# A change to a kernel

A Trainium2 kernel in raw Bass. Each change is traced through the code before it is run; then its result is given, and at the end why.

## The inputs

The reference program's inputs, by name, type and shape:

~~~text
L0_attn_hidden_states: float32 [8, 256, 256]
L0_attn_wq: float32 [256, 2048]
L0_attn_wk: float32 [256, 512]
L0_attn_wv: float32 [256, 512]
L0_attn_wo: float32 [2048, 256]
L0_attn_query_scale: float32 [128]
L0_attn_key_scale: float32 [128]
L0_ffn_Wg: float32 [8, 256, 256]
L0_ffn_Wu: float32 [8, 256, 256]
L0_ffn_Wd: float32 [8, 256, 256]
L0_ffn_Ga: float32 [2, 256, 64]
L0_ffn_Gb: float32 [2, 64, 256]
L0_ffn_Ua: float32 [2, 256, 64]
L0_ffn_Ub: float32 [2, 64, 256]
L0_ffn_Da: float32 [2, 256, 64]
L0_ffn_Db: float32 [2, 64, 256]
L0_ffn_Wr: float32 [256, 8]
L0_ffn_temperature: float32 [1]
L0_c: float32 [8, 256]
L0_wmod: float32 [256, 1536]
~~~

## The kernel

This version passes the check below. Parts that the changes do not touch are left out, as marked.

~~~python
from contextlib import ExitStack
import numpy as np
import concourse.bass as bass
from concourse import mybir
F32 = mybir.dt.float32
F32R = mybir.dt.float32r
ALU = mybir.AluOpType
ACT = mybir.ActivationFunctionType
AX_X = mybir.AxisListType.X
P = 128
B, S, E = 8, 256, 256
H, KV, D = 16, 4, 128
# ... lines 13 to 15 left out
NE, F, R, NL = 8, 256, 64, 2
TT = S // P
KT = E // P
NT = B * TT
SLOTS = H // 2
QKV = (2 * KV + H) * D
CHUNK = 512
CHUNKS = QKV // CHUNK
CENTER = 1.0 / np.e
LOWER, UPPER = 0.5 - float(np.log(4.0 / 3.0)), 0.5
SCALE = 1.0 / float(np.sqrt(D)) / CAP
ORDER = (NL, NL + 1, *range(NL), *range(NL + 2, NE))
LOW = {e: n for e, n in enumerate(ORDER) if n < NL}
# ... lines 29 to 47 stand in the diff
FIRST_OF = {e: min(m for m, tile in enumerate(TILES) if tile[0] == e) for e in range(NE)}
LAST_OF = {e: max(m for m, tile in enumerate(TILES) if tile[0] == e) for e in range(NE)}
SLOT_UP = {59: [0], 60: [1], 61: [2], 62: [3], 63: [4], 64: [5, 6], 65: [7]}
# ... lines 51 to 63 stand in the diff
EXPERT_STEPS = {FIRST_OF[e] - 2: [(e, 0), (e, 1), (e, 2)] for e in range(3, NE)}
EXPERT_STEPS |= {FIRST_OF[2] - 2: [(2, 0), (2, 1)], FIRST_OF[2] - 1: [(2, 2)]}
# ... lines 66 to 83 stand in the diff
def second(s, place):
# ... lines 85 to 92 stand in the diff
        here += [("h2", second(s, 6))] if second(s, 6) is not None else []
        here += [("l", second(s, 7))] if second(s, 7) is not None else []
        for key in here:
            order.append((key, 0 if s > SHARED else (order[-1][1] + 1) % 2))
    return order + [(("h2", B - 1), 0), (("l", B - 1), 0)]
TURN_LIST = turn_list()
TURN = {key: n for n, (key, bank) in enumerate(TURN_LIST)}
def bank_of(key):
    return TURN_LIST[TURN[key]][1]
# ... lines 102 to 113 left out
def build(nc, a, out):
    ctx = ExitStack()
    at = [-(-nc.sbuf_base // 32) * 32]
    def place(name, shape, dt, offset):
        return nc.alloc_sbuf_tensor_at(name, shape, dt, offset=offset)
    def sb(name, shape, dt=F32):
        offset = at[0]
        at[0] += -(-4 * int(np.prod(shape[1:])) // 32) * 32
        return place(name, shape, dt, offset)
    def ps(name, shape):
        return ctx.enter_context(nc.psum_tensor(name, shape, F32))
    def sem(name):
        return ctx.enter_context(nc.semaphore(name))
    with ctx:
        x_all = sb("x_all", [P, NT, E])
        modc = sb("modc", [P, B, 8])
        ident = sb("ident", [P, P])
        powers = sb("powers", [P, 18])
# ... lines 132 to 141 left out
        kcol = sb("kcol", [P, 1])
# ... lines 143 to 145 left out
        first = sb("first", [P, 4, TT])
        veps, rstd, minus, shift = (first[:, n, :] for n in range(4))
        shift2 = sb("shift2", [P, NT])
        ssq = sb("ssq", [P, 2, 4])
        root = sb("root", [P, 2, 4])
# ... lines 151 to 156 stand in the diff
        scT = sb("scT", [P, KT, B])
        wo_at = at[0]
        wo_hi = sb("wo_hi", [P, H, E], F32R)
        wo_lo = sb("wo_lo", [P, H, E], F32R)
        k_at = [0, 0]
        kT_hi, kT_lo, vaug = [None, None], [None, None], [None, None]
# ... lines 163 to 168 left out
        qT_hi, qT_lo = [None, None], [None, None]
# ... lines 170 to 172 left out
        probs_at = at[0]
# ... lines 174 to 183 left out
        prod = sb("prod", [P, 2, 2, 4, D])
        rows_at = at[0]
        rows = sb("rows", [P, RING, 4, D])
        sq_at = at[0]
        sq = sb("sq", [P, 2, 4, D])
# ... lines 189 to 191 left out
        cs = sb("cs", [P, TT, 2, D])
        at[0] += 4 * 2 * E
        raw_at = at[0]
        raw_e = sb("raw_e", [P, 2, 6, F])
# ... lines 196 to 201 stand in the diff
        h2f += [place("h2f6", [P, KT, S], F32, w_at + 4 * BLOCK + HALF), place("h2f7", [P, KT, S], F32, probs_at)]
        h2_hi = [place(f"h2_hi{n}", [P, KT, 2 * S], F32R, w_at + n * BLOCK) for n in range(4)]
        h2_lo = [place(f"h2_lo{n}", [P, KT, 2 * S], F32R, w_at + (CHUNKS + n) * BLOCK) for n in range(4)]
# ... lines 205 to 218 left out
        def raw_w(c):
            kind, n = LOADS[c]
            return raw_p[:, n] if kind == "w" else raw_o[:, n % RAW_RING]
        wmod_sb = x_all[:, TT:TT + 6 * KT, :].rearrange("p (k j) e -> p k (j e)", k=KT)
        grow, gabs, gsgn, gfin = (spare[0:B, n, :] for n in range(4))
        gates_dram = nc.dram_tensor("gate_rows_dram", (B, 2 * E), F32, kind="Internal").ap()
        ps_proj = ps("ps_proj", [P, 2, 512])
        ps_turn = ps("ps_turn", [P, 2, 512])
# ... lines 227 to 233 left out
        raw_in = [sem(f"raw_in{n}") for n in range(len(LOADS))]
        expert_in = [sem("expert_in0"), sem("expert_in1")]
        wmod_in = [sem("wmod_first"), sem("wmod_rest")]
# ... lines 237 to 239 left out
        cs_in = sem("cs_in")
# ... lines 241 to 252 left out
        prologue_done = sem("prologue_done")
        w_first = sem("w_first")
        w_hi_done = sem("w_hi_done")
        w_lo_done = sem("w_lo_done")
# ... lines 257 to 261 left out
        h_mod = sem("h_mod")
# ... lines 263 to 268 stand in the diff
        root_ready = sem("root_ready")
        eps_added = sem("eps_added")
        rnorm_ready = sem("rnorm_ready")
        rot_sum = sem("rot_sum")
        rows_ready = sem("rows_ready")
        rope_turned = sem("rope_turned")
        v_ready = sem("v_ready")
        k_hi = sem("k_hi")
        k_split = sem("k_split")
        q_hi = sem("q_hi")
        q_split = sem("q_split")
# ... lines 280 to 329 left out
        @block.sync
# ... lines 331 to 352 stand in the diff
            def gate(b):
                sp.dma_start(gates_a[:, b % 2, :], gates_dram[b, 0:E].unsqueeze(0).broadcast_to([P, E])).then_inc(gates_in[b % 2], 16)
            def expert(e):
                sp.dma_start(raw_e[:, e % 2], a["we"][:, e]).then_inc(expert_in[e % 2], 16)
# ... lines 357 to 384 left out
        def _(pe):
# ... lines 386 to 389 left out
            def modulation_columns(dst, blocks):
                for j, block_of in enumerate(blocks):
                    for et in range(KT):
                        for k in range(KT):
                            at = block_of * E + et * P
                            mm = pe.matmul(dst[:, (2 * j + et) * B:(2 * j + et + 1) * B], wmod_sb[:, k, at:at + P],
# ... lines 396 to 398 left out
            def bank_free(n, bank):
                key = before(n, bank)
                if key is None:
                    return
                kind, *of = key
                if kind == "h":
                    pe.wait_ge(h_split, of[0] + 1)
                elif kind == "h2":
                    pe.wait_ge(h2_mod, 2 * of[0] + 2)
                elif kind == "l":
# ... lines 409 to 418 stand in the diff
                    pe.wait_ge(ident_in, 16)
                bank_free(TURN[("h", b)], bank)
                pe.wait_ge(ln_done, 2 * b + 2)
                for k in range(KT):
                    for t in range(TT):
                        mm = pe.transpose(ps_turn[:, bank, k * S + t * P:k * S + (t + 1) * P], xn[:, t, k * P:(k + 1) * P], ident[:])
                mm.then_inc(h_turned, 1)
# ... lines 426 to 435 stand in the diff
                pe.wait_ge(o_rows_ready, TT * s + TT)
                for t in range(TT):
                    for h in range(2):
# ... lines 439 to 452 stand in the diff
                    pe.wait_ge(w_lo_done, LOADS.index(("w", c)) + 1)
                for k in range(KT):
                    mm = three(ps_proj[:, u % 2, :], h_hi[:, k, t * P:(t + 1) * P], h_lo[:, k, t * P:(t + 1) * P],
                               w_hi[:, c, k, :], w_lo[:, c, k, :], k == 0, k == KT - 1)
                mm.then_inc(proj_ready, 1)
# ... lines 458 to 465 stand in the diff
                    q = slice(2 * pair, 2 * pair + 2)
                    mm = three(ps_s[:, t, :], kT_hi[b % 2][:, t, g, :], kT_lo[b % 2][:, t, g, :],
                               qT_hi[g % 2][:, q, :].rearrange("p h s -> p (h s)"),
                               qT_lo[g % 2][:, q, :].rearrange("p h s -> p (h s)"), True, True)
                mm.then_inc(scores_ready, 1)
# ... lines 471 to 508 left out
            def router_logits(b):
# ... lines 510 to 513 left out
                for t in range(TT):
                    for k in range(KT):
                        mm = pe.matmul(ps_turn[:, bank, t * NE:(t + 1) * NE], h2f[b][:, k, t * P:(t + 1) * P], wr[:, k, :],
                                       start=(t == 0 and k == 0), stop=(k == KT - 1), skip_group_check=True)
                mm.then_inc(logits_ready, 1)
            def up(g):
# ... lines 520 to 523 left out
                if e == 0:
                    pe.wait_ge(h2_split, 1 + max(BATCH_OF_H2.index(b) for b in (2 * n, 2 * n + 1)))
                pair = up_pair(g)
# ... lines 527 to 533 stand in the diff
                    for k in range(KT):
                        mm = three(dst, we_hi[e % 2][:, w0 + k, f * P:(f + 1) * P], we_lo[e % 2][:, w0 + k, f * P:(f + 1) * P],
                                   h2_hi[n][:, k, :], h2_lo[n][:, k, :], k == 0, k == KT - 1)
                    mm.then_inc(gu_ready, 1)
# ... lines 538 to 574 left out
            def slot(s):
                units, turns = units_of(s), turns_of(s)
                if live(s):
                    scores(s)
                if live(s - 2):
                    turn_o(s - 2)
                if live(s - 1):
                    weighted(s - 1, 0)
                for bb, p in units[:1]:
                    project(bb, p)
                for g in SLOT_UP.get(s, ())[:1]:
                    up(g)
                if live(s - 1):
                    weighted(s - 1, 1)
                for bb, r in turns[:1]:
                    turn_rows(bb, r)
                for bb, p in units[1:]:
                    project(bb, p)
                for bb, r in turns[1:]:
                    turn_rows(bb, r)
                if turns_h(s):
                    turn_h(s // SLOTS + 1)
                if (b2 := second(s, 6)) is not None:
                    turn_h2(b2)
                if (b2 := second(s, 7)) is not None:
                    router_logits(b2)
                for d in SLOT_DOWN.get(s, ()):
                    down(d)
                if live(s - 2):
                    out_proj(s - 2)
                for g in SLOT_UP.get(s, ())[1:]:
                    up(g)
            def keep_busy(count):
                for _ in range(count):
                    pe.matmul(ps_s[:, 1, 0:P], probs[:, 0, 0:P], probs[:, 0, 0:P], start=True, stop=True, skip_group_check=True)
            pe.wait_ge(zeroed, 1)
            keep_busy(12)
            pe.wait_ge(silu_c, 1)
            pe.wait_ge(wmod_in[0], 16)
# ... lines 614 to 633 stand in the diff
                if m == NEXT + 1:
# ... lines 635 to 645 left out
        def _(act):
            act.dma_start(cT[:], a["cT"]).then_inc(c_in, 16)
            act.dma_start(powers[:], a["powers"]).then_inc(powers_in, 16)
            act.dma_start(ident[:], a["ident"]).then_inc(ident_in, 16)
# ... lines 650 to 652 left out
            def split_w(c):
# ... lines 654 to 661 stand in the diff
                act.wait_ge(h_turned, b + 1)
                for k in range(KT):
                    part_of = ps_turn[:, bank, k * S:(k + 1) * S]
                    act.activation(part_of, part_of, ACT.Identity,
                                   bias=modc[:, b, k:k + 1], scale=modc[:, b, 2 + k:3 + k]).then_inc(h_mod, 1)
# ... lines 667 to 681 left out
            def h_head(b):
                act.wait_ge(h_mod, 2 * b + 2)
                if b:
                    act.wait_ge(proj_ready, NP * b)
                act.activation(h_hi[:].rearrange("p k s -> p (k s)"), ps_turn[:, bank_of(("h", b)), :], ACT.Copy).then_inc(h_hi_done, 1)
# ... lines 687 to 694 stand in the diff
                        act.wait_ge(prologue_done, 3)
# ... lines 696 to 732 stand in the diff
# ... lines 733 to 741 left out
            def modulate2(b):
# ... lines 743 to 746 left out
                for k in range(KT):
                    act.activation(h2f[b][:, k, :], ps_turn[:, bank, k * S:(k + 1) * S], ACT.Identity,
# ... lines 749 to 755 stand in the diff
                if e in LOW:
                    act.wait_ge(we_added, 3 * LOW[e] + m3 + 1)
# ... lines 758 to 791 left out
            def slot(s):
# ... lines 793 to 803 left out
                for bb, p in units[1:]:
                    square(bb, p)
                for bb, r in turns[1:]:
# ... lines 807 to 813 stand in the diff
                if turns_h(s):
                    modulate(s // SLOTS + 1)
                    h_head(s // SLOTS + 1)
# ... lines 817 to 831 left out
            def columns(n, src):
                cols = src[:, 0:4 * B].rearrange("p (j b) -> p b j", b=B)
                act.wait_ge(mod_cols, n + 1)
                act.activation(modc[:, :, 4 * n:4 * n + 2], cols[:, :, 0:2], ACT.Copy).then_inc(mod_ready, 1)
                act.activation(modc[:, :, 4 * n + 2:4 * n + 4], cols[:, :, 2:4], ACT.Copy, bias=1.0).then_inc(mod_ready, 1)
            columns(0, ps_s[:, 0, :])
            act.wait_ge(mod_ready, 2)
# ... lines 839 to 850 stand in the diff
# ... lines 851 to 864 left out
        def _(dve):
# ... lines 866 to 881 left out
            def head_w(c):
                kind, n = LOADS[c]
                dve.wait_ge(raw_in[c], 16)
                dve.tensor_copy(w_hi[:, n], raw_w(c)).then_inc(w_first, 1)
            def split_w(c):
                kind, n = LOADS[c]
                lo, hi = (w_lo[:, n], w_hi[:, n]) if kind == "w" else (
                    v[:, 4 * n:4 * n + 4, :].rearrange("p (k h) e -> p k (h e)", k=KT) for v in (wo_lo, wo_hi))
                dve.wait_ge(w_hi_done, c) if c else dve.wait_ge(w_first, 1)
                dve.tensor_tensor(lo, raw_w(c), hi, ALU.subtract).then_inc(w_lo_done, 1)
            def h_tail(b):
# ... lines 893 to 935 stand in the diff
                dve.wait_ge(pv_ready, TT * s + t + 1)
                dve.reciprocal(rden[:, t, :], o[:, :, D]).then_inc(rden_done, 1)
# ... lines 938 to 988 left out
            def split_first(m3):
                sl = slice(2 * m3, 2 * m3 + 2)
                dve.wait_ge(we_hi_done, m3 + 1)
                dve.tensor_tensor(we_lo[0][:, sl, :], raw_e[:, 0, sl, :], we_hi[0][:, sl, :], ALU.subtract).then_inc(we_first, 1)
# ... lines 993 to 1097 left out
            def slot(s, pending):
# ... lines 1099 to 1116 left out
                for bb, p in units[:1]:
                    inverse(bb, p)
                for bb, p in units[1:]:
# ... lines 1120 to 1131 stand in the diff
                    aggregate(b - 1)
                for c in SLOT_SPLIT.get(s, ()):
# ... lines 1134 to 1142 stand in the diff
                    mid_tail(g)
                for d in SLOT_DOWN.get(s, ()):
# ... lines 1145 to 1152 left out
            dve.scalar_tensor_tensor(kcol[:], qks[:, 0:1], SCALE, qks[:, 1:2], ALU.mult, ALU.mult).then_inc(prologue_done, 1)
            dve.memset(vaug[0][:, :, :, D:D + 1], 1.0).then_inc(prologue_done, 1)
            dve.memset(vaug[1][:, :, :, D:D + 1], 1.0).then_inc(prologue_done, 1)
            head_w(0)
# ... lines 1157 to 1164 stand in the diff
            residual(B - 1)
# ... lines 1166 to 1190 left out
        def _(pool):
            def inv_std(b):
                pool.wait_ge(ln_dve, 4 * b + 4)
                if b:
                    pool.wait_ge(ln_done, 2 * b)
                pool.tensor_tensor(veps[:], mv[:, :, 1], powers[:, 8:8 + TT], ALU.add).then_inc(veps_done, 1)
                pool.wait_ge(veps_done, b + 1)
                if b == 0:
                    pool.tensor_tensor(rstd[:], veps[:], powers[:, 4:4 + TT], ALU.pow).then_inc(ln_rstd, 1)
                    return
                pool.tensor_tensor(minus[:], mv[:, :, 0], powers[:, 16:16 + TT], ALU.mult).then_inc(ln_minus, 1)
                pool.tensor_tensor(rstd[:], veps[:], powers[:, 4:4 + TT], ALU.pow).then_inc(ln_pow, 1)
                pool.wait_ge(ln_minus, b)
                pool.wait_ge(ln_pow, b)
                pool.tensor_tensor(shift[:], minus[:], rstd[:], ALU.mult).then_inc(ln_rstd, 1)
            def inv_std2(b):
                of = slice(TT * b, TT * b + TT)
# ... lines 1208 to 1210 left out
                pool.tensor_tensor(shift2[:, of], mv2[:, of, 0], powers[:, 16:16 + TT], ALU.mult).then_inc(ln2_minus, 1)
                pool.tensor_tensor(rstd2[:, of], veps2[:, of], powers[:, 4:4 + TT], ALU.pow).then_inc(ln2_pow, 1)
                pool.wait_ge(ln2_minus, b + 1)
# ... lines 1214 to 1247 stand in the diff
                late, early = cross[0][:, :, P:S], cross[1][:, :, 0:P]
# ... lines 1249 to 1264 left out
            def rest_of_output(n):
# ... lines 1266 to 1268 left out
                for half in range(2):
                    sl = slice(2 * half, 2 * half + 2)
                    gb = gates_b[:, 2 * n + half, :].unsqueeze(1).broadcast_to([P, TT, E])
                    pool.tensor_tensor(acc[n][:, sl, :], acc[n][:, sl, :], gb, ALU.mult).then_inc(base_mul, 1)
                    pool.wait_ge(base_mul, 2 * n + half + 1)
                    pool.tensor_tensor(acc[n][:, sl, :], acc[n][:, sl, :], x_all[:, 4 * n + 2 * half:4 * n + 2 * half + 2, :],
                                       ALU.add).then_inc(base_done, 1)
# ... lines 1276 to 1282 stand in the diff
                for bb, p in pending:
# ... lines 1284 to 1289 stand in the diff
                for bb, p in units[1:]:
                    norm_of(bb, p)
                for e, m3 in SLOT_EXPERT.get(s, ()):
                    if (e, m3) not in ((0, 0), (0, 1)):
                        split_e(e, m3)
                return units[1:]
            pool.memset(probs[:, 0, 0:P], 0.0).then_inc(zeroed, 1)
# ... lines 1297 to 1304 stand in the diff
                for e, m3 in EXPERT_STEPS.get(m, ()):
                    split_e(e, m3)
# ... lines 1307 to 1318 left out
    powers = np.empty((P, 16 + TT), np.float32)
# ... lines 1320 to 1338 left out
        "wqkv": np.stack([tiles(blocks[c], CHUNK) for c in range(CHUNKS)], axis=1),
        "wo": tiles(v["attn_wo"], E).reshape(P, 4, KT, 2 * E),
        "wmod": tiles(v["wmod"], 6 * E),
# ... lines 1342 to 1357 left out
~~~

## The check

Each version is built for the chip and then run in the instruction-level simulator with its race detector on. The run must end, and the outputs must be finite and agree with the reference within bounds. A version can fail by a data race, a semaphore race, a deadlock, NaN or inf, wrong values, a read of memory that it has not written, or a refusal by the build. The simulator fills memory that was never written with NaN and refuses most reads of bytes that still belong to an earlier tile.

## Change 1, to the kernel above

~~~diff
--- before.py
+++ after.py
@@ -29,19 +29,24 @@
 WK, WQ, WV = 0, (1, 2, 4, 5), 3
 PROJ = [("k", 0, 0), ("k", 0, 1), ("q", 0, 0), ("q", 0, 1), ("v", 0, 0), ("q", 1, 0),
         ("q", 1, 1), ("v", 0, 1), ("q", 2, 0), ("q", 2, 1), ("q", 3, 0), ("q", 3, 1)]
+PROJ_FIRST = [("q", 0, 0), ("q", 0, 1), ("k", 0, 0), ("k", 0, 1), ("v", 0, 0), ("v", 0, 1),
+              ("q", 1, 0), ("q", 1, 1), ("q", 2, 0), ("q", 2, 1), ("q", 3, 0), ("q", 3, 1)]
+HEAD = 4
+HEAD_TURN = [("q", 0, 0), ("k", 0, 0), ("k", 0, 1), ("q", 0, 1)]
 NP = len(PROJ)
 ROT = [u for u in PROJ if u[0] != "v"]
+ROT_FIRST = HEAD_TURN + [u for u in PROJ_FIRST[HEAD:] if u[0] != "v"]
 NR = len(ROT)
 NQ = NR - TT
 RING = 4
 SLOT_PROJ = [[(0, 8)], [(0, 9), (0, 10)], [(0, 11)], [(1, 0), (1, 1)], [(1, 2)], [(1, 3), (1, 4)], [(1, 5)], [(1, 6), (1, 7)]]
 SLOT_TURN = [[(0, 5)], [(0, 6)], [(0, 7)], [(0, 8), (0, 9)], [(1, 0)], [(1, 1), (1, 2)], [(1, 3)], [(1, 4)]]
 ALL = B * SLOTS
-FIRST, LAST = -3, ALL + 1
-FIRST_PROJ = {-3: (0, 1), -2: (2, 3), -1: (4, 5), 0: (6, 7), 1: (8, 9), 2: (10, 11)}
-FIRST_TURN = {-2: (0, 1), -1: (2, 3), 0: (4,), 1: (5,), 2: (6, 7), 3: (8, 9)}
-LOADS = [("w", 0), ("w", 1), ("w", 3), ("w", 2), ("w", 4), ("w", 5), ("o", 0), ("o", 1), ("o", 2), ("o", 3)]
-SLOT_SPLIT = {-3: [2], -2: [3], -1: [4], 0: [5], 1: [6], 3: [7], 5: [8], 7: [9]}
+LAST = ALL + 1
+FIRST_PROJ = [[(0, 4), (0, 5), (0, 6), (0, 7)], [(0, 8)], [(0, 9)], [(0, 10), (1, 0)], [(0, 11), (1, 1)], [(1, 2), (1, 3)], [(1, 4), (1, 5)], [(1, 6), (1, 7)]]
+FIRST_TURN = [[], [(0, 4), (0, 5)], [(0, 6)], [(0, 7)], [(0, 8), (1, 0)], [(0, 9), (1, 1)], [(1, 2), (1, 3)], [(1, 4)]]
+LOADS = [("w", 1), ("w", 0), ("w", 3), ("w", 2), ("w", 4), ("o", 0), ("w", 5), ("o", 1), ("o", 2), ("o", 3)]
+SLOT_SPLIT = {1: [6], 3: [7], 5: [8], 7: [9]}
 RAW_RING = 3
 LATE = NT // 4 - 1
 TILES = [(e, n) for e in range(2) for n in range(LATE)] + [(0, LATE), (1, LATE)] + [(e, n) for e in range(2, NE) for n in range(NT // 4)]
@@ -51,13 +56,14 @@
 SLOT_DOWN = {61: [0], 62: [1], 63: [2], 64: [3], 65: [4, 5]}
 NEXT = 4
 SMOOTH = 14
-SLOT_H2 = {56: [0], 57: [1], 59: [2, 4], 60: [3, 5], 63: [6]}
+SLOT_H2 = {52: [0], 53: [1], 55: [2], 56: [3], 59: [4], 60: [5], 63: [6]}
+H2_AFTER = [2, 4, 7, 8]
 SLOT_EXPERT = {57: [(0, 0)], 58: [(0, 1)], 60: [(0, 2)], 62: [(1, 0), (1, 1)], 63: [(1, 2)]}
 ROUTE_FROM = {g: 16 * g + 24 for g in range(LATE)}
 SLOT_ROUTE = {ROUTE_FROM[g] + at: [(g, n)] for g in range(LATE - 1) for n, at in enumerate((0, 2, 3, 5, 6, 7, 8, 9, 10, 11, 12, 13, 14))}
 SLOT_ROUTE_EXP = {ROUTE_FROM[g] + at: (g, n) for g in range(LATE) for n, at in enumerate((1, 3 if g == LATE - 1 else 4))}
 SLOT_ROUTE |= {ROUTE_FROM[LATE - 1] + at: [(LATE - 1, n) for n in pieces] for at, pieces in
-               {0: (0,), 2: (1, 2), 4: (3, 4), 5: (5, 6), 6: (7, 8), 7: (9, 10), 8: (11, 12)}.items()}
+               {0: (0,), 3: (1, 2), 5: (3, 4), 6: (5, 6), 7: (7, 8), 8: (9, 10), 9: (11, 12)}.items()}
 LATE_ROUTE = {2 * NEXT + 3: [0], 2 * NEXT + 4: [1, 2], 2 * NEXT + 5: [3, 4], 2 * NEXT + 6: [5, 6, 7], 2 * NEXT + 7: [8, 9, 10, 11, 12]}
 LATE_ROUTE_EXP = {NEXT + 2: 0, NEXT + 3: 1}
 LOW_STEPS = {NEXT + 1: [0, 1], NEXT + 2: [2], NEXT + 4: [3], NEXT + 5: [4, 5]}
@@ -66,18 +72,26 @@
 STEPS = 27
 BATCH_OF_H2 = [b for s in sorted(SLOT_H2) for b in SLOT_H2[s]] + [B - 1]
 SHARED = 60
-def rot_of(p):
-    return ROT.index(PROJ[p])
+def unit(b, p):
+    return PROJ[p] if b else PROJ_FIRST[p]
+def rot(b, r):
+    return ROT[r] if b else ROT_FIRST[r]
+def nth(b, r):
+    return NR * b + r - HEAD
+def nth_of(b, p):
+    return nth(b, (ROT if b else ROT_FIRST).index(unit(b, p)))
+def nth_q(b, r):
+    return NQ * b + r - TT - (HEAD - TT) if b else r - HEAD
+def nth_k(b, r):
+    return TT * (b - 1) + r
 def live(s):
     return 0 <= s < ALL
 def units_of(s):
     b, i = divmod(s, SLOTS)
-    first = [(0, p) for p in FIRST_PROJ.get(s, ())]
-    return first + [(b + later, p) for later, p in SLOT_PROJ[i] if 0 < b + later < B]
+    return FIRST_PROJ[s] if s < SLOTS else [(b + later, p) for later, p in SLOT_PROJ[i] if b + later < B]
 def turns_of(s):
     b, i = divmod(s, SLOTS)
-    first = [(0, r) for r in FIRST_TURN.get(s, ())]
-    return first + [(b + later, r) for later, r in SLOT_TURN[i] if 0 < b + later < B]
+    return FIRST_TURN[s] if s < SLOTS else [(b + later, r) for later, r in SLOT_TURN[i] if b + later < B]
 def turns_h(s):
     b, i = divmod(s, SLOTS)
     return i == 2 and 0 <= b < B - 1
@@ -85,8 +99,8 @@
     b, i = divmod(s, SLOTS)
     return b - 1 if i == place and 1 <= b < B else None
 def turn_list():
-    order = [(("h", 0), 0)]
-    for s in range(FIRST, LAST + 1):
+    order = [(("h", 0), 0)] + [(("r", 0, r), (r + 1) % 2) for r in range(HEAD)]
+    for s in range(LAST + 1):
         here = [("o", s - 2)] if live(s - 2) else []
         here += [("r", b, r) for b, r in turns_of(s)]
         here += [("h", s // SLOTS + 1)] if turns_h(s) else []
@@ -151,6 +165,8 @@
         roote = sb("roote", [P, 2, 4])
         rnorm = sb("rnorm", [P, 2, 4])
         knorm = sb("knorm", [P, 2, TT, 4])
+        head_sums, head_root, head_roote = (sb(f"head_{v}", [P, HEAD, 4]) for v in ("sums", "root", "roote"))
+        head_rnorm = sb("head_rnorm", [P, TT, 4])
         rden = sb("rden", [P, TT, 2])
         qks = sb("qks", [P, 2])
         cT = sb("cT", [P, KT, B])
@@ -196,6 +212,7 @@
         h2f_at = at[0]
         h2f = [sb(f"h2f{b}", [P, KT, S]) for b in range(4)]
         BLOCK, HALF = 4 * KT * CHUNK, 4 * 6 * F
+        kprod = place("kprod", [P, 2, 4, D], F32, probs_at + 4 * 4 * S)
         raw_p = place("raw_p", [P, CHUNKS, KT, CHUNK], F32, wo_at)
         spare = place("spare", [P, 4, 2 * E], F32, h2f_at)
         h2f += [place(f"h2f{b}", [P, KT, S], F32, raw_at + HALF + (b - 4) * BLOCK // 2) for b in (4, 5)]
@@ -263,6 +280,8 @@
         h_hi_done = sem("h_hi_done")
         h_split = sem("h_split")
         proj_ready = sem("proj_ready")
+        head_square, head_rotated, head_rooted, head_eps, head_inverse, head_sum, head_q, head_k, head_knorm, head_turned, head_hi, head_lo = (
+            sem(f"head_{v}") for v in ("square", "rotated", "rooted", "eps", "inverse", "sum", "q", "k", "knorm", "turned", "hi", "lo"))
         square_ready = sem("square_ready")
         summed = sem("summed")
         rotated = sem("rotated")
@@ -331,22 +350,24 @@
         def _(sp):
             sp.dma_start(x_all[:, 0:TT, :], a["x"][:, 0:TT, :]).then_inc(x_in[0], 16)
             sp.dma_start(wmod_sb[:, :, 0:2 * E], a["wmod"][:, :, 0:2 * E]).then_inc(wmod_in[0], 16)
+            def weights(c):
+                kind, n = LOADS[c]
+                sp.dma_start(raw_w(c), a["wqkv"][:, n] if kind == "w" else a["wo"][:, n]).then_inc(raw_in[c], 16)
             for c in range(2):
-                sp.dma_start(raw_w(c), a["wqkv"][:, LOADS[c][1]]).then_inc(raw_in[c], 16)
+                weights(c)
             sp.dma_start(cs[:], a["cs"]).then_inc(cs_in, 16)
-            for c in range(2, CHUNKS):
-                sp.dma_start(raw_w(c), a["wqkv"][:, LOADS[c][1]]).then_inc(raw_in[c], 16)
-                if c == 3:
-                    sp.dma_start(wmod_sb[:, :, 2 * E:], a["wmod"][:, :, 2 * E:]).then_inc(wmod_in[1], 16)
-            for c in range(CHUNKS, CHUNKS + RAW_RING):
-                sp.dma_start(raw_w(c), a["wo"][:, LOADS[c][1]]).then_inc(raw_in[c], 16)
+            for c in range(2, 4):
+                weights(c)
+            sp.dma_start(wmod_sb[:, :, 2 * E:], a["wmod"][:, :, 2 * E:]).then_inc(wmod_in[1], 16)
+            for c in range(4, len(LOADS) - 1):
+                weights(c)
             sp.wait_ge(mod_rows, 1)
             sp.dma_start(x_all[:, TT:NT, :], a["x"][:, TT:NT, :]).then_inc(x_in[1], 16)
             sp.dma_start(wr[:], a["wr"]).then_inc(small_in, 16)
             sp.dma_start(tri[:], a["tri"]).then_inc(small_in, 16)
             sp.dma_start(temp[:], a["temp"]).then_inc(small_in, 16)
             sp.wait_ge(w_lo_done, CHUNKS + 1)
-            sp.dma_start(raw_w(CHUNKS + RAW_RING), a["wo"][:, RAW_RING]).then_inc(raw_in[CHUNKS + RAW_RING], 16)
+            weights(len(LOADS) - 1)
             sp.wait_ge(gate_rows, 5)
             sp.dma_start(gates_dram, gfin).then_inc(gates_out, 16)
             sp.wait_ge(gates_out, 16)
@@ -409,10 +430,12 @@
                     pe.wait_ge(logits_read, of[0] + 1)
                 elif kind == "o":
                     pe.wait_ge(o_split, of[0] + 1)
-                elif of[1] < TT:
-                    pe.wait_ge(k_split, TT * of[0] + of[1] + 1)
-                else:
-                    pe.wait_ge(q_split, NQ * of[0] + of[1] - TT + 1)
+                elif of[0] == 0 and of[1] < HEAD:
+                    pe.wait_ge(head_lo, of[1] + 1)
+                elif rot(*of)[0] == "k":
+                    pe.wait_ge(k_split, nth_k(*of) + 1)
+                else:
+                    pe.wait_ge(q_split, nth_q(*of) + 1)
             def turn_h(b):
                 bank = bank_of(("h", b))
                 if b == 0:
@@ -426,10 +449,18 @@
             def turn_rows(b, r):
                 bank = bank_of(("r", b, r))
                 bank_free(TURN[("r", b, r)], bank)
-                pe.wait_ge(rows_ready, NR * b + r + 1)
+                pe.wait_ge(rows_ready, nth(b, r) + 1)
                 for i in range(4):
-                    mm = pe.transpose(ps_turn[:, bank, i * P:(i + 1) * P], rows[:, (NR * b + r) % RING, i, :], ident[:])
+                    mm = pe.transpose(ps_turn[:, bank, i * P:(i + 1) * P], rows[:, nth(b, r) % RING, i, :], ident[:])
                 mm.then_inc(rope_turned, 1)
+            def turn_head(r):
+                kind, g, t = HEAD_TURN[r]
+                bank = bank_of(("r", 0, r))
+                bank_free(TURN[("r", 0, r)], bank)
+                pe.wait_ge(head_k if kind == "k" else head_q, t + 1)
+                for i in range(4):
+                    mm = pe.transpose(ps_turn[:, bank, i * P:(i + 1) * P], rows[:, r, i, :], ident[:])
+                mm.then_inc(head_turned, 1)
             def turn_o(s):
                 bank = bank_of(("o", s))
                 bank_free(TURN[("o", s)], bank)
@@ -439,14 +470,16 @@
                         mm = pe.transpose(ps_turn[:, bank, (2 * t + h) * P:(2 * t + h + 1) * P], o_rows[:, t, h, :], ident[:])
                 mm.then_inc(o_turned, 1)
             def project(b, p):
-                kind, g, t = PROJ[p]
+                kind, g, t = unit(b, p)
                 u = NP * b + p
                 if u >= 2:
                     b2, p2 = divmod(u - 2, NP)
-                    if PROJ[p2][0] == "v":
-                        pe.wait_ge(v_ready, TT * b2 + PROJ[p2][2] + 1)
+                    if u - 2 < HEAD:
+                        pe.wait_ge(head_square if unit(b2, p2)[0] == "k" else head_rotated, p2 + 1)
+                    elif unit(b2, p2)[0] == "v":
+                        pe.wait_ge(v_ready, TT * b2 + unit(b2, p2)[2] + 1)
                     else:
-                        pe.wait_ge(rotated, NR * b2 + rot_of(p2) + 1)
+                        pe.wait_ge(rotated, nth_of(b2, p2) + 1)
                 pe.wait_ge(h_split, b + 1)
                 c = WK if kind == "k" else WV if kind == "v" else WQ[g]
                 if b == 0:
@@ -458,8 +491,12 @@
             def scores(s):
                 b, i = divmod(s, SLOTS)
                 g, pair = divmod(i, 2)
-                pe.wait_ge(q_split, NQ * b + 2 + 2 * g)
-                pe.wait_ge(k_split, TT * b + TT)
+                if s < 2:
+                    pe.wait_ge(head_lo, HEAD)
+                else:
+                    pe.wait_ge(q_split, nth_q(b, (HEAD if b == 0 else TT + 2) + 2 * g - 1))
+                if b:
+                    pe.wait_ge(k_split, nth_k(b, TT))
                 if s:
                     pe.wait_ge(exp_done, s)
                 for t in range(TT):
@@ -527,7 +564,7 @@
                 if (was := last_with(up_pair, g)) is not None:
                     pe.wait_ge(mid_done, was + 1)
                 elif pair == 0:
-                    pe.wait_ge(rotated, NR * B)
+                    pe.wait_ge(rotated, nth(B, 0))
                 else:
                     pe.wait_ge(exp_done, ALL)
                 for dst, w0 in ((ps_g[pair], 0), (ps_u[pair], 2)):
@@ -614,20 +651,23 @@
             modulation_columns(ps_s[:, 0, :], (0, 1))
             turn_h(0)
             keep_busy(6)
-            slot(FIRST)
-            keep_busy(4)
-            slot(FIRST + 1)
+            for p in range(TT):
+                project(0, p)
+            keep_busy(6)
+            for p in range(TT, HEAD):
+                project(0, p)
+            turn_head(0)
             pe.wait_ge(wmod_in[1], 16)
             modulation_columns(ps_o[:], (3, 4))
+            for r in range(1, HEAD):
+                turn_head(r)
             for j, block_of in enumerate((2, 5)):
                 for k in range(KT):
                     mm = pe.matmul(ps_y[0:B, j * E:(j + 1) * E], scT[:, k, :],
                                    wmod_sb[:, k, block_of * E:(block_of + 1) * E],
                                    start=(j == 0 and k == 0), stop=(k == KT - 1), skip_group_check=True)
             mm.then_inc(mod_rows, 1)
-            for s in range(FIRST + 2, LAST + 1):
-                if s <= 0:
-                    keep_busy(4)
+            for s in range(LAST + 1):
                 slot(s)
             for m in range(NEXT, len(TILES)):
                 up(2 * m)
@@ -654,8 +694,8 @@
                 kind, n = LOADS[c]
                 dst = w_hi[:, n] if kind == "w" else wo_hi[:, 4 * n:4 * n + 4, :].rearrange("p (k h) e -> p k (h e)", k=KT)
                 act.wait_ge(raw_in[c], 16)
-                if c >= CHUNKS:
-                    act.wait_ge(w_lo_done, CHUNKS)
+                if kind == "o":
+                    act.wait_ge(w_lo_done, 5 if n == 0 else CHUNKS + 1)
                 act.activation(dst, raw_w(c), ACT.Copy).then_inc(w_hi_done, 1)
             def modulate(b):
                 bank = bank_of(("h", b))
@@ -687,8 +727,8 @@
             def square(b, p):
                 u = NP * b + p
                 act.wait_ge(proj_ready, u + 1)
-                if PROJ[p][0] == "v":
-                    t = PROJ[p][2]
+                if unit(b, p)[0] == "v":
+                    t = unit(b, p)[2]
                     if b >= 2:
                         act.wait_ge(pv_ready, TT * SLOTS * (b - 1))
                     if b == 0:
@@ -696,37 +736,62 @@
                     act.activation(vaug[b % 2][:, t, :, 0:D], ps_proj[:, u % 2, :].rearrange("p (h d) -> p h d", h=KV),
                                    ACT.Copy).then_inc(v_ready, 1)
                 else:
-                    n = NR * b + rot_of(p)
-                    if n >= 2:
-                        act.wait_ge(summed, n - 1)
+                    n = nth_of(b, p)
+                    if b == 0:
+                        if n >= 2:
+                            act.wait_ge(root_ready, n - 1)
+                        for h in range(4):
+                            squared = act.activation(sq[:, n % 2, h, :], ps_proj[:, u % 2, h * D:(h + 1) * D], ACT.Square,
+                                                     accum_out=ssq[:, n % 2, h:h + 1])
+                        squared.then_inc(square_ready, 1)
+                        return
+                    if n >= nth(1, 2):
+                        act.wait_ge(summed, n - 1 - nth(1, 0))
                     act.activation(sq[:, n % 2].rearrange("p h d -> p (h d)"), ps_proj[:, u % 2, :], ACT.Square).then_inc(square_ready, 1)
+            def head_squares(p):
+                if unit(0, p)[0] == "k":
+                    act.wait_ge(head_rotated, p + 1)
+                act.wait_ge(proj_ready, p + 1)
+                for h in range(4):
+                    squared = act.activation(sq[:, p % 2, h, :], ps_proj[:, p % 2, h * D:(h + 1) * D], ACT.Square,
+                                             accum_out=head_sums[:, p, h:h + 1])
+                squared.then_inc(head_square, 1)
+            def head_rounded(r):
+                kind, g, t = HEAD_TURN[r]
+                src = ps_turn[:, bank_of(("r", 0, r)), :].rearrange("p (h q) -> p h q", h=4)
+                act.wait_ge(head_turned, r + 1)
+                if kind == "k":
+                    act.wait_ge(prologue_done, 1)
+                    act.activation(kT_hi[0][:, t], src, ACT.Copy, scale=kcol[:, 0:1]).then_inc(head_hi, 1)
+                else:
+                    act.activation(qT_hi[0][:, :, t * P:(t + 1) * P], src, ACT.Copy).then_inc(head_hi, 1)
             def k_head(b, r):
                 bank = bank_of(("r", b, r))
-                act.wait_ge(rope_turned, NR * b + r + 1)
-                if b == 0:
-                    act.wait_ge(prologue_done, 1)
+                act.wait_ge(rope_turned, nth(b, r) + 1)
                 if b >= 2:
                     act.wait_ge(scores_ready, SLOTS * (b - 1))
                 act.activation(kT_hi[b % 2][:, r], ps_turn[:, bank, :].rearrange("p (h q) -> p h q", h=KV), ACT.Copy,
                                scale=kcol[:, 0:1]).then_inc(k_hi, 1)
             def q_head(b, r):
-                kind, g, t = ROT[r]
+                kind, g, t = rot(b, r)
                 bank = bank_of(("r", b, r))
-                act.wait_ge(rope_turned, NR * b + r + 1)
+                act.wait_ge(rope_turned, nth(b, r) + 1)
                 if (group := 4 * b + g) >= 2:
                     act.wait_ge(scores_ready, 2 * group - 2)
                 act.activation(qT_hi[g % 2][:, :, t * P:(t + 1) * P], ps_turn[:, bank, :].rearrange("p (h q) -> p h q", h=4),
                                ACT.Copy).then_inc(q_hi, 1)
             def turned(b, r):
-                if ROT[r][0] == "k":
+                if rot(b, r)[0] == "k":
                     k_head(b, r)
                 else:
                     q_head(b, r)
             def soft(s):
                 b, i = divmod(s, SLOTS)
                 act.wait_ge(scores_ready, s + 1)
-                if i == 0:
-                    act.wait_ge(rnorm_ready, NR * b + TT)
+                if s == 0:
+                    act.wait_ge(head_knorm, TT)
+                elif i == 0:
+                    act.wait_ge(rnorm_ready, nth(b, TT))
                 for t in range(TT):
                     act.activation(ps_s[:, t, :], ps_s[:, t, :], ACT.Tanh,
                                    scale=knorm[:, b % 2, t, i // 2:i // 2 + 1]).then_inc(tanh_done, 1)
@@ -749,7 +814,7 @@
                                    bias=modc[:, b, 4 + k:5 + k], scale=modc[:, b, 6 + k:7 + k]).then_inc(h2_mod, 1)
             def h2_head(b):
                 act.wait_ge(h2_mod, 2 * b + 2)
-                act.wait_ge(proj_ready, NP * (B - 1) + 8)
+                act.wait_ge(proj_ready, NP * (B - 1) + H2_AFTER[b // 2])
                 act.activation(h2_hi[b // 2][:, :, b % 2 * S:(b % 2 + 1) * S], h2f[b][:], ACT.Copy).then_inc(h2_hi_done, 1)
             def split_e(e, m3):
                 sl = slice(2 * m3, 2 * m3 + 2)
@@ -807,7 +872,7 @@
                     turned(bb, r)
                 for g in SLOT_UP.get(s, ())[:1]:
                     gate_of(g)
-                if s % SLOTS == 1 and 0 <= s < ALL - SLOTS:
+                if s == 2 or s % SLOTS == 1 and 1 < s < ALL - SLOTS:
                     norm_rows(s // SLOTS + 1)
                 if (b2 := second(s, 4)) is not None:
                     second_rows(b2)
@@ -839,12 +904,21 @@
             modulate(0)
             h_head(0)
             split_w(1)
-            slot(FIRST)
-            slot(FIRST + 1)
+            split_w(2)
+            head_squares(0)
+            head_squares(1)
+            split_w(3)
+            head_squares(2)
+            head_rounded(0)
+            head_squares(3)
+            for r in range(1, HEAD):
+                head_rounded(r)
             columns(1, ps_o[:])
+            split_w(4)
+            split_w(5)
             act.wait_ge(mod_rows, 1)
             act.activation(grow, ps_y[0:B, :], ACT.Copy).then_inc(gate_rows, 1)
-            for s in range(FIRST + 2, LAST + 1):
+            for s in range(LAST + 1):
                 slot(s)
             for m in range(NEXT, len(TILES)):
                 gate_of(2 * m)
@@ -893,43 +967,76 @@
                 dve.wait_ge(h_hi_done, b + 1)
                 dve.tensor_tensor(h_lo[:].rearrange("p k s -> p (k s)"), ps_turn[:, bank_of(("h", b)), :],
                                   h_hi[:].rearrange("p k s -> p (k s)"), ALU.subtract).then_inc(h_split, 1)
+            def head_rotate(p):
+                kind, g, t = unit(0, p)
+                src = ps_proj[:, p % 2, :].rearrange("p (h d) -> p h d", h=4).unsqueeze(1).broadcast_to([P, 2, 4, D])
+                dst = kprod[:] if kind == "k" else prod[:, t]
+                if p == 0:
+                    dve.wait_ge(cs_in, 16)
+                if kind == "q":
+                    dve.wait_ge(head_square, p + 1)
+                else:
+                    dve.wait_ge(proj_ready, p + 1)
+                    if t:
+                        dve.wait_ge(head_k, t)
+                dve.tensor_tensor(dst, src, cs[:, t].unsqueeze(2).broadcast_to([P, 2, 4, D]), ALU.mult).then_inc(head_rotated, 1)
+            def head_keys(t):
+                turned = kprod[:, 1].rearrange("p h (a d) -> p h a d", a=2)[:, :, ::-1, :]
+                dve.wait_ge(head_rotated, TT + t + 1)
+                dve.tensor_tensor(rows[:, HEAD_TURN.index(("k", 0, t))].rearrange("p h (a d) -> p h a d", a=2),
+                                  kprod[:, 0].rearrange("p h (a d) -> p h a d", a=2), turned, ALU.add).then_inc(head_k, 1)
+            def head_inverse_q(t):
+                dve.wait_ge(head_eps, t + 1)
+                dve.reciprocal(head_rnorm[:, t, :], head_roote[:, t, :]).then_inc(head_inverse, 1)
+            def head_inverse_k(t):
+                dve.wait_ge(head_eps, TT + t + 1)
+                dve.reciprocal(knorm[:, 0, t, :], head_roote[:, TT + t, :]).then_inc(head_knorm, 1)
+            def head_rest(r):
+                kind, g, t = HEAD_TURN[r]
+                src = ps_turn[:, bank_of(("r", 0, r)), :].rearrange("p (h q) -> p h q", h=4)
+                dve.wait_ge(head_hi, r + 1)
+                if kind == "k":
+                    dve.scalar_tensor_tensor(kT_lo[0][:, t], src, kcol[:, 0:1], kT_hi[0][:, t], ALU.mult, ALU.subtract).then_inc(head_lo, 1)
+                else:
+                    q = slice(t * P, (t + 1) * P)
+                    dve.tensor_tensor(qT_lo[0][:, :, q], src, qT_hi[0][:, :, q], ALU.subtract).then_inc(head_lo, 1)
             def rotate(b, p):
-                if PROJ[p][0] == "v":
+                if unit(b, p)[0] == "v":
                     return
-                n = NR * b + rot_of(p)
-                t = PROJ[p][2]
+                n = nth_of(b, p)
+                t = unit(b, p)[2]
                 src = ps_proj[:, (NP * b + p) % 2, :].rearrange("p (h d) -> p h d", h=4).unsqueeze(1).broadcast_to([P, 2, 4, D])
-                if b == 0:
-                    dve.wait_ge(cs_in, 16)
                 dve.wait_ge(square_ready, n + 1)
-                if n >= 2:
+                if b:
                     dve.wait_ge(root_ready, n - 1)
-                dve.tensor_reduce(ssq[:, n % 2, :], sq[:, n % 2], AX_X, ALU.add).then_inc(summed, 1)
+                    dve.tensor_reduce(ssq[:, n % 2, :], sq[:, n % 2], AX_X, ALU.add).then_inc(summed, 1)
                 if n >= 2:
                     dve.wait_ge(rows_ready, n - 1)
+                else:
+                    dve.wait_ge(head_q, n + 1)
                 dve.tensor_tensor(prod[:, n % 2], src, cs[:, t].unsqueeze(2).broadcast_to([P, 2, 4, D]), ALU.mult).then_inc(rotated, 1)
             def inverse(b, p):
-                if PROJ[p][0] == "v":
+                if unit(b, p)[0] == "v":
                     return
-                n = NR * b + rot_of(p)
+                n = nth_of(b, p)
                 dve.wait_ge(eps_added, n + 1)
-                if PROJ[p][0] == "k":
+                if unit(b, p)[0] == "k":
                     if b >= 2:
                         dve.wait_ge(tanh_done, TT * SLOTS * (b - 1))
-                    dve.reciprocal(knorm[:, b % 2, PROJ[p][2], :], roote[:, n % 2, :]).then_inc(rnorm_ready, 1)
+                    dve.reciprocal(knorm[:, b % 2, unit(b, p)[2], :], roote[:, n % 2, :]).then_inc(rnorm_ready, 1)
                 else:
                     dve.reciprocal(rnorm[:, n % 2, :], roote[:, n % 2, :]).then_inc(rnorm_ready, 1)
             def turned_tail(b, r):
-                kind, g, t = ROT[r]
+                kind, g, t = rot(b, r)
                 bank = bank_of(("r", b, r))
                 src = ps_turn[:, bank, :].rearrange("p (h q) -> p h q", h=4)
                 if kind == "k":
-                    dve.wait_ge(k_hi, TT * b + r + 1)
+                    dve.wait_ge(k_hi, nth_k(b, r) + 1)
                     dve.scalar_tensor_tensor(kT_lo[b % 2][:, r], src, kcol[:, 0:1], kT_hi[b % 2][:, r],
                                              ALU.mult, ALU.subtract).then_inc(k_split, 1)
                 else:
                     q = slice(t * P, (t + 1) * P)
-                    dve.wait_ge(q_hi, NQ * b + r - TT + 1)
+                    dve.wait_ge(q_hi, nth_q(b, r) + 1)
                     dve.tensor_tensor(qT_lo[g % 2][:, :, q], src, qT_hi[g % 2][:, :, q], ALU.subtract).then_inc(q_split, 1)
             def normalise(s, t):
                 o = ps_o[:, 0:2 * (D + 1)].rearrange("p (h d) -> p h d", h=2)
@@ -1120,12 +1227,15 @@
                     rotate(bb, p)
                 for bb, r in turns[1:]:
                     turned_tail(bb, r)
-                if i == 0 and 0 <= b < B - 1:
+                if i == (0 if b else 1) and 0 <= b < B - 1:
                     norm_stats(b + 1)
                 if (b2 := second(s, 7)) is not None:
                     read_logits(b2)
                 if turns_h(s):
                     h_tail(b + 1)
+                for e, m3 in SLOT_EXPERT.get(s, ()):
+                    if (e, m3) in ((0, 0), (0, 1)):
+                        split_first(m3)
                 if i == 2 and 1 <= b <= B:
                     statistics(b - 1)
                 if i == 3 and b >= 1:
@@ -1134,9 +1244,6 @@
                     split_w(c)
                 for g in SLOT_UP.get(s, ())[:1]:
                     product(g)
-                for e, m3 in SLOT_EXPERT.get(s, ()):
-                    if (e, m3) in ((0, 0), (0, 1)):
-                        split_first(m3)
                 for b2 in SLOT_H2.get(s, ()):
                     h2_tail(b2)
                 for g in SLOT_UP.get(s, ())[:1]:
@@ -1157,8 +1264,25 @@
             split_w(0)
             h_tail(0)
             split_w(1)
+            split_w(2)
+            head_rotate(0)
+            head_rotate(1)
+            head_inverse_q(0)
+            head_rotate(2)
+            head_keys(0)
+            head_inverse_q(1)
+            head_rotate(3)
+            head_rest(0)
+            head_keys(1)
+            for r in range(1, HEAD):
+                head_rest(r)
+            split_w(3)
+            for t in range(TT):
+                head_inverse_k(t)
+            split_w(4)
+            split_w(5)
             pending = []
-            for s in range(FIRST, LAST + 1):
+            for s in range(LAST + 1):
                 pending = slot(s, pending)
                 if s == 4:
                     gate_values()
@@ -1214,34 +1338,54 @@
                 pool.wait_ge(ln2_pow, b + 1)
                 pool.tensor_tensor(shift2[:, of], shift2[:, of], rstd2[:, of], ALU.mult).then_inc(ln2_rstd, 1)
             def norm_of(b, p):
-                if PROJ[p][0] == "v":
+                if unit(b, p)[0] == "v":
                     return
-                n = NR * b + rot_of(p)
-                pool.wait_ge(summed, n + 1)
+                n = nth_of(b, p)
+                if b == 0:
+                    pool.wait_ge(square_ready, n + 1)
+                else:
+                    pool.wait_ge(summed, n + 1 - nth(1, 0))
                 if n >= 2:
                     pool.wait_ge(rnorm_ready, n - 1)
                 pool.tensor_tensor(root[:, n % 2, :], ssq[:, n % 2, :], powers[:, 0:4], ALU.pow).then_inc(root_ready, 1)
                 pool.wait_ge(root_ready, n + 1)
                 pool.tensor_tensor(roote[:, n % 2, :], root[:, n % 2, :], powers[:, 12:16], ALU.add).then_inc(eps_added, 1)
             def unit_rows(b, p):
-                if PROJ[p][0] == "v":
+                if unit(b, p)[0] == "v":
                     return
-                n = NR * b + rot_of(p)
+                n = nth_of(b, p)
                 turned = prod[:, n % 2, 1].rearrange("p h (a d) -> p h a d", a=2)[:, :, ::-1, :]
                 whole = prod[:, n % 2, 0].rearrange("p h (a d) -> p h a d", a=2)
                 pool.wait_ge(rotated, n + 1)
-                if PROJ[p][0] == "k":
+                if unit(b, p)[0] == "k":
                     if n >= RING:
                         pool.wait_ge(rope_turned, n + 1 - RING)
                     pool.tensor_tensor(rows[:, n % RING].rearrange("p h (a d) -> p h a d", a=2), whole, turned, ALU.add).then_inc(rows_ready, 1)
                     return
                 pool.tensor_tensor(whole, whole, turned, ALU.add).then_inc(rot_sum, 1)
-                pool.wait_ge(rot_sum, NQ * b + rot_of(p) - TT + 1)
+                pool.wait_ge(rot_sum, nth_q(b, (ROT if b else ROT_FIRST).index(unit(b, p))) + 1)
                 pool.wait_ge(rnorm_ready, n + 1)
                 if n >= RING:
                     pool.wait_ge(rope_turned, n + 1 - RING)
+                else:
+                    pool.wait_ge(head_turned, n + 1)
                 pool.tensor_tensor(rows[:, n % RING], prod[:, n % 2, 0], rnorm[:, n % 2, :].unsqueeze(2).broadcast_to([P, 4, D]),
                                    ALU.mult).then_inc(rows_ready, 1)
+            def head_queries(t):
+                turned = prod[:, t, 1].rearrange("p h (a d) -> p h a d", a=2)[:, :, ::-1, :]
+                whole = prod[:, t, 0].rearrange("p h (a d) -> p h a d", a=2)
+                head_norm(t)
+                pool.wait_ge(head_rotated, t + 1)
+                pool.tensor_tensor(whole, whole, turned, ALU.add).then_inc(head_sum, 1)
+                pool.wait_ge(head_sum, t + 1)
+                pool.wait_ge(head_inverse, t + 1)
+                pool.tensor_tensor(rows[:, HEAD_TURN.index(("q", 0, t))], prod[:, t, 0], head_rnorm[:, t, :].unsqueeze(2).broadcast_to([P, 4, D]),
+                                   ALU.mult).then_inc(head_q, 1)
+            def head_norm(p):
+                pool.wait_ge(head_square, p + 1)
+                pool.tensor_tensor(head_root[:, p, :], head_sums[:, p, :], powers[:, 0:4], ALU.pow).then_inc(head_rooted, 1)
+                pool.wait_ge(head_rooted, p + 1)
+                pool.tensor_tensor(head_roote[:, p, :], head_root[:, p, :], powers[:, 12:16], ALU.add).then_inc(head_eps, 1)
             def apply_mask(s):
                 cross = [probs[:, s % 2, at:at + 2 * S].rearrange("p (h q) -> p h q", h=2) for at in (0, 2 * S)]
                 pool.wait_ge(exp_done, s + 1)
@@ -1276,7 +1420,7 @@
             def slot(s, pending):
                 b, i = divmod(s, SLOTS)
                 units = units_of(s)
-                if i == 1 and 0 <= b < B - 1:
+                if i == 1 and 0 < b < B - 1:
                     inv_std(b + 1)
                 if (b2 := second(s, 4)) is not None:
                     inv_std2(b2)
@@ -1284,6 +1428,8 @@
                     unit_rows(bb, p)
                 if live(s):
                     apply_mask(s)
+                if s == 2:
+                    inv_std(1)
                 for bb, p in units[:1]:
                     norm_of(bb, p)
                     unit_rows(bb, p)
@@ -1297,8 +1443,12 @@
             zero = pool.to_reg(0.0)
             pool.wait_ge(powers_in, 16)
             inv_std(0)
+            for t in range(TT):
+                head_queries(t)
+            for p in range(TT, HEAD):
+                head_norm(p)
             pending = []
-            for s in range(FIRST, LAST + 1):
+            for s in range(LAST + 1):
                 pending = slot(s, pending)
             inv_std2(B - 1)
             for m in range(NEXT, len(TILES)):
~~~

### Trace

1. Inventory, in the diff's order.
 - Tables: `PROJ_FIRST`, `HEAD = 4`, `FIRST_PROJ`/`FIRST_TURN` become lists for slots 0 to 7. `LOADS`, `SLOT_SPLIT`, `SLOT_H2`, `H2_AFTER` and the route slots change.
 - Helpers `nth`, `nth_of`, `nth_q`, `nth_k` renumber the counts of `rotated`, `rows_ready`, `q_split` and `k_split`. `turn_list` puts four head turns first.
 - SBUF: `head_sums`, `head_root`, `head_roote`, `head_rnorm`, and `kprod` placed over probs. Twelve `head_*` semaphores.
 - SP: loads through `weights(c)`.
 - PE: `bank_free`, `turn_rows`, `turn_head`, `project`, `scores`, `up`, a new prologue.
 - ACT: `split_w`, `square` (batch 0 with `accum_out`), `head_squares`, `head_rounded`, `soft`, `h2_head`, `norm_rows` at slot 2.
 - DVE: `head_rotate`, `head_keys`, inverses, `head_rest`, `rotate`, moved `norm_stats` and `split_first`.
 - Pool: `norm_of`, `unit_rows`, `head_queries`, `head_norm`, `inv_std(1)` moved.

2. Head projections, `ps_proj` reuse. u=2 waits `head_rotated` 1. `head_rotate(0)` is a q unit and waits `head_square` 1, so ACT and DVE have both left bank 0. u=3 waits `head_rotated` 2. u=4 follows p2=2, a k unit: `head_square` 3, and `head_squares(2)` first waits `head_rotated` 3. u=5 is alike with 4. The two readers of a bank are also kept apart, which the collision rule in the Trainium skill's PSUM page demands. Closed.

3. Head rows. `HEAD_TURN` puts q0 in rows 0, k0 in 1, k1 in 2, q1 in 3. `kprod` is rewritten by `head_rotate(3)` after `head_k` 1, so its read has ended. `turn_head(r)` waits `head_k` or `head_q` at t+1. Banks are 1,0,1,0; r=1 follows ("h",0) in bank 0 through `h_split`, and r=2 and 3 wait `head_lo` 1 and 2. `pool.wait_ge(head_turned, n + 1)` guards rows n=0 to 3. These hold.

4. `ssq` and `sq`. Batch 0 squares with n≥2 wait `root_ready` n-1. DVE's first write of `ssq`, n=6, waits `root_ready` 5, which covers n=4 in the same half. `sq` at n=8 waits `summed` 1, the reduction of n=6. The slots agree.

5. Is the wait of `scores` the right count? The old one was `NQ * b + 2 + 2 * g`. Now `nth_q(b, (HEAD if b == 0 else TT + 2) + 2 * g - 1)`. For s=2: b=0, g=1, so r = 4+2-1 = 5 and `nth_q` = 5-4 = 1. The wait is `q_split` ≥ 1. Group 1 consists of r=4 (q,1,0) and r=5 (q,1,1). `turned_tail(0,4)` brings `q_split` to 1 and `turned_tail(0,5)` to 2. The count needed is 2; `nth_q` is an index, and `bank_free` adds 1 to it where this line does not. For b=1, g=0 the value is 8+3-2-2 = 7 against 8 needed, so it is short everywhere after the head.

6. Does another line close s=2? `scores(2)` reads all of `qT_hi[1][:, q, :]` and `qT_lo[1][:, q, :]`, both halves of 128 columns. Slot 1 on PE ends with `turn_rows(0, 5)` as `turns[1:]`. No `turn_h` (i=1), no `down`, no `out_proj` follows. `bank_free` for ("r",0,5) looks to bank 0's earlier key ("r",0,3), thus `head_lo` 4, not `q_split`. `k_split` is skipped at b=0. `exp_done` 2 comes from `expo(1)` on ACT. ACT's slot head is left out, but the low half is DVE's write, announced only by `q_split` 2, and no printed wait before `scores(2)` asks for it. The matmuls and the write of `qT_lo[1][:, :, P:2P]` are therefore unordered. The value there would not yet have been written for this group.

7. Next, does slot 3 run? PE counts of `proj_ready`: head 4, slot 0 gives 8, slot 1 gives 9, slot 2 gives 10. At slot 2 `turns_h` is true, so ACT runs `modulate(1)` and `h_head(1)`, with `act.wait_ge(proj_ready, NP * b)` = 12. PE slot 3: `project(0, 10)` gives 11, then `project(1, 0)` waits `h_split` 2. `h_split` 2 is `h_tail(1)`, after `h_hi_done` 2, after `h_head(1)`. `project(0, 11)` stands in slot 4 behind it. So 12 never comes: ACT and PE wait on each other.

8. The same interleaving on Pool: `norm_of(1, 0)` has n=6 and waits `root_ready` 7 after its own increment. Earlier ones are n=0 to 4, making 6 in all, and n=5 is queued behind. That also can never end. Both follow from `FIRST_PROJ`, which puts `(0, 11)` in slot 4, behind `turn_h(1)` and `(1, 0)`.

9. Remaining. `split_w` for the first "o" (c=5) waits `w_lo_done` 5, which covers splits 0 to 4, so raw blocks 1,0,3,2,4 over `wo_at` have been read. The later ones wait 7, all w and one o. DVE's `split_w(5)` follows `w_hi_done` 5 or more. `up` waits `rotated` `nth(B, 0)` = 76 = 80-4, all non-head rotations. `soft(0)` waits `head_knorm` 2, both reciprocals. Space added is about 256 bytes of head statistics a partition; the total cannot be formed from the print.

10. Weighing. Two faults stand: an unordered read in `scores(2)`, at the start of PE slot 2, and a certain hang whose PE side is reached in slot 3. The missing order exists on every schedule and its access executes before the cycle closes, so a detector that reports at the access should speak first. If races are reported only after a completed run, the hang would be seen instead. The forecast is a data race on the qT tiles of group 1, with deadlock the close second.

Verdict before the run: it fails with a data race (chance of passing: 2 in 100).

### Result

The version read memory that it had not written, or went out of bounds.

~~~text
RuntimeError: Attempt to read data for sbuf tensor qT_hi1_96 (id: 53) accessed memory that's partially uninitialized
~~~

## Trying a fix

Steps 5 and 6 found it: `qT_hi1_96` is group 1's `qT_hi[1]`, "partially uninitialized" because `scores(2)` waits for `q_split` 1, not 2. A repair must turn that index into a count. Steps 7 and 8's order in `FIRST_PROJ`, repeated in `FIRST_TURN`, needs mending too.

~~~diff
--- before.py
+++ after.py
@@ -44,6 +44,6 @@
 ALL = B * SLOTS
 LAST = ALL + 1
-FIRST_PROJ = [[(0, 4), (0, 5), (0, 6), (0, 7)], [(0, 8)], [(0, 9)], [(0, 10), (1, 0)], [(0, 11), (1, 1)], [(1, 2), (1, 3)], [(1, 4), (1, 5)], [(1, 6), (1, 7)]]
-FIRST_TURN = [[], [(0, 4), (0, 5)], [(0, 6)], [(0, 7)], [(0, 8), (1, 0)], [(0, 9), (1, 1)], [(1, 2), (1, 3)], [(1, 4)]]
+FIRST_PROJ = [[(0, 4), (0, 5), (0, 6), (0, 7)], [(0, 8), (0, 9)], [(0, 10), (0, 11)], [(1, 0), (1, 1)], [(1, 2)], [(1, 3), (1, 4)], [(1, 5)], [(1, 6), (1, 7)]]
+FIRST_TURN = [[], [(0, 4), (0, 5)], [(0, 6), (0, 7)], [(0, 8), (0, 9)], [(1, 0)], [(1, 1), (1, 2)], [(1, 3)], [(1, 4)]]
 LOADS = [("w", 1), ("w", 0), ("w", 3), ("w", 2), ("w", 4), ("o", 0), ("w", 5), ("o", 1), ("o", 2), ("o", 3)]
 SLOT_SPLIT = {1: [6], 3: [7], 5: [8], 7: [9]}
@@ -495,5 +495,5 @@
                     pe.wait_ge(head_lo, HEAD)
                 else:
-                    pe.wait_ge(q_split, nth_q(b, (HEAD if b == 0 else TT + 2) + 2 * g - 1))
+                    pe.wait_ge(q_split, nth_q(b, (HEAD if b == 0 else TT + 2) + 2 * g - 1) + 1)
                 if b:
                     pe.wait_ge(k_split, nth_k(b, TT))
~~~

`scores(2)` now waits for `q_split` 2, and `scores(8)` for 8. All twelve batch 0 projections precede `turn_h(1)` in slot 2, so `h_head(1)` gets `proj_ready` 12, and rotations and turns keep the order of `nth`. From slot 3 the tables equal `SLOT_PROJ` and `SLOT_TURN`. The new risk is `project(0, 10)` one slot earlier, needing `split_w(6)` from slot 1. Left-out slot lines and the moved routing pieces could still hide a fault. Chance of passing: 66 in 100.

The patched version passed the check.

The run confirms that the three edited lines pass together in the simulator, not on a chip; none was run alone, and the hang of step 7 was never reached. `FIRST_TURN[1]` is the same in both versions, and the added `project(0, 9)` in slot 1 does not wait for `q_split`, so of the three lines only the `+ 1` orders the read in `scores(2)`. The `+ 1` cures the fault: it restores the count and orders no more than the read needs. The new tables give up the single projections of slots 1 and 2 and the mixing of batches 0 and 1 in slots 3 to 5, where slot 5 mixed turns only. No other printed use of `nth_q` in a wait lacks its count.

## Why change 1 failed

The rule comes from the code: where a wait for at least a count is all that orders a read after its writes, it must count the last of them, so the index of that write needs one more. Before the change `NQ * b + 2 + 2 * g` was such a count, and the old `FIRST_PROJ`, with `2: (10, 11)` as its last entry, kept batch 0's projections ahead of `turn_h(1)`. The Trainium skill's architecture page says engines meet only through semaphores, so a chip could multiply stale bytes; that was not run.

The trace in hindsight. Steps 5 and 6 reached the line and the arithmetic. Step 10 went wrong with "a data race on the qT tiles of group 1". Step 6 had already said the value "would not yet have been written", but it followed `qT_lo` and did not ask whether those bytes had ever been written. Of the `qT_hi` tiles `head_rounded` writes only `qT_hi[0]`, and s=2 is PE's first read of `qT_hi[1]`. With NaN fill and written-byte tracking, that is a read of unwritten memory.

The hang of step 7 recounts correctly: 11 of the 12 projections. Step 8's count holds too: `root_ready` 7 needs n=5, which is queued behind. With the hang of step 7, though, Pool would stop before that wait, because ACT stands in slot 2 at `h_head(1)` and never reaches the `square(0, 10)` of slot 3 that `norm_of(0, 10)` needs. The hang was not run, as the read stopped the program first. The patched version lacks it: `(0, 11)` now stands in slot 2, ahead of `turn_h(1)` and of `(1, 0)`, so `proj_ready` reaches 12.

Step 9's "about 256 bytes" is wrong. Three tiles of 64 bytes and one of 32 make 224.

To carry over. When absolute wait counts are rewritten through an index helper, check at the first trip that each use gives a count: the index of the last write plus 1, or the index one past it, as in `nth_k(b, TT)`. If the missed write would be the first into those bytes, the report may be an uninitialised read rather than a race.
